# A change to a kernel

A Trainium2 kernel in raw Bass. Each change is traced through the code before it is run; then its result is given, and at the end why.

## The inputs

From the reference program:

~~~python
kernel_name = 'mk_adj_preln_d2_adj_256_c91f43'
~~~

The reference program's inputs, by name, type and shape:

~~~text
x: float32 [16, 1024, 256]
adj: int32 [16, 1024, 1024]
L0_gnn_a_0: float32 [256, 1]
L0_gnn_a_1: float32 [256, 1]
L0_gnn_a_2: float32 [256, 1]
L0_gnn_a_3: float32 [256, 1]
L1_gnn_W: float32 [4, 256, 64]
L1_gnn_a_src: float32 [4, 5, 64]
L1_gnn_a_dst: float32 [4, 5, 64]
L1_gnn_bias: float32 [4, 64]
L1_gnn_ln_gamma: float32 [4, 64]
L1_gnn_ln_beta: float32 [4, 64]
~~~

## The kernel

This version passes the check below. Parts that the changes do not touch are left out, as marked.

~~~python
from contextlib import ExitStack
import concourse.bass as bass
from concourse import mybir
ALU = mybir.AluOpType
ACT = mybir.ActivationFunctionType
F32 = mybir.dt.float32
# ... lines 7 to 12 stand in the diff
R = N // P
C = D // P
K0 = 4
# ... lines 16 to 25 stand in the diff
    def did(self, ins):
        ins.then_inc(self.sem, 1)
        self.n += 1
    def settle(self):
        self.eng.wait_ge(self.sem, self.start + self.n)
def constants(nc, ctx, ins):
    sb = lambda name, shape, dt: ctx.enter_context(nc.sbuf_tensor(name, shape, dt))
    sem = lambda name: ctx.enter_context(nc.semaphore(name))
    k = {
# ... lines 35 to 45 stand in the diff
        sm = lambda name: own.enter_context(nc.semaphore(name))
        attn_rows = tb("attn_rows", [2 * HT, E], F32)
        attn_cols = tb("attn_cols", [E, 2 * HT], F32)
        wT = tb("wT", [E, H, D], F32)
        rows = tb("rows", [1, 3, D], F32)
        ones = tb("ones", [1, P], F32)
        ps_wT = pb("ps_wT", [P, 2, 512])
        ps_wa = pb("ps_wa", [P, C, 2 * HT])
# ... lines 54 to 56 left out
        filled, ident_ready, turned, turned_out, folded, spread = (
            sm(n) for n in ("filled", "ident_ready", "turned", "turned_out", "folded", "spread"))
        block = own.enter_context(nc.Block())
        @block.sync
        def _(sp):
            for h in range(H):
                sp.dma_start(wa[:, :, h * E:(h + 1) * E],
                             ins["L1_gnn_W"][h].rearrange("(c p) e -> p c e", p=P)).then_inc(w_in, 16)
            for k_, name in enumerate(["L0_gnn_a_0", "L0_gnn_a_1", "L0_gnn_a_2", "L0_gnn_a_3"]):
                sp.dma_start(aT[:, :, k_:k_ + 1],
                             ins[name].rearrange("(c p) o -> p c o", p=P),
                             allow_slow_non_contiguous=True).then_inc(w_in, 16)
            sp.wait_ge(w_in, 16 * (H + K0))
        @block.scalar
        def _(act):
            for i, name in enumerate(["L1_gnn_a_src", "L1_gnn_a_dst"]):
                act.dma_start(attn_rows[i * HT:(i + 1) * HT, :],
                              ins[name].rearrange("h t e -> (h t) e")).then_inc(attn_in, 16)
            for i, name in enumerate(["L1_gnn_bias", "L1_gnn_ln_gamma", "L1_gnn_ln_beta"]):
                act.dma_start(rows[:, i, :], ins[name].rearrange("(o h) e -> o (h e)", o=1)).then_inc(rows_in, 16)
            act.wait_ge(rows_in, 48)
# ... lines 78 to 96 stand in the diff
                for c in range(C):
                    last = pe.transpose(ps_wT[0:E, h // 2, (h % 2) * D + c * P:(h % 2) * D + (c + 1) * P],
                                        wa[:, c, h * E:(h + 1) * E], ident[:])
# ... lines 100 to 106 stand in the diff
            pe.wait_ge(turned_out, 2)
            for c in range(C):
                for h in range(H):
                    for s in range(2):
                        col = s * HT + h * T1
                        last = pe.matmul(ps_wa[:, c, col:col + T1], wT[:, h, c * P:(c + 1) * P],
                                         attn_cols[:, col:col + T1], start=True, stop=True)
            last.then_inc(folded, 1)
        @block.vector
        def _(dve):
            dve.wait_ge(turned, 1)
            dve.tensor_copy(wT[:].rearrange("p (a b) d -> p a (b d)", a=2), ps_wT[0:E, :, :]).then_inc(turned_out, 1)
            dve.tensor_copy(attn_cols[:], ps_at[0:E, 0:2 * HT]).then_inc(turned_out, 1)
            dve.wait_ge(spread, 1)
            flat = bgb[:].rearrange("p a d -> p (a d)")
# ... lines 122 to 132 stand in the diff
        sem = lambda name: ctx.enter_context(nc.semaphore("g_" + name))
        xs = sb("xs", [P, R, D], F32)
        hs = sb("hs", [P, R, D], F32)
        hT = sb("hT", [P, C, N], F32)
        stats = sb("stats", [P, R, 6], F32)
        mv = sb("mv", [P, R, 2], F32)
        sd = sb("sd", [P, R], F32)
        rstd = sb("rstd", [P, R], F32)
        shift = sb("shift", [P, R], F32)
        adj_t = sb("adj_t", [P, N], I32)
        masks = sb("masks", [P, T1 + 1, N], U8)
        lhs = sb("lhs", [P, K0, C, P], F32)
        S = sb("S", [P, N], F32)
        tmp = sb("tmp", [P, N], F32)
        probs = sb("probs", [P, N], F32)
        pT = sb("pT", [P, R, P], F32)
        neg = sb("neg", [P, N], F32)
        nm = sb("nm", [P, 1], F32)
        rs = sb("rs", [P, 1], F32)
        rinv = sb("rinv", [P, 1], F32)
        hw = sb("hw", [P, R, WN], F32)
# ... lines 154 to 157 left out
        hst = sb("hst", [P, H, 6], F32)
# ... lines 159 to 164 left out
        x_in, adj_in, masked = sem("x_in"), sem("adj_in"), sem("masked")
        stats_ready, sd_ready, norm_ready, h_ready = sem("stats_ready"), sem("sd_ready"), sem("norm_ready"), sem("h_ready")
        hT_psum, hT_ready = sem("hT_psum"), sem("hT_ready")
        ln_step, t0_step, t1_step = sem("ln_step"), sem("t0_step"), sem("t1_step")
        lhs_ready, e_ready, e_copied, e_used = sem("lhs_ready"), sem("e_ready"), sem("e_copied"), sem("e_used")
        m_ready, p_ready, pt_psum, pt_ready = sem("m_ready"), sem("p_ready"), sem("pt_psum"), sem("pt_ready")
        o_ready, o_used = sem("o_ready"), sem("o_used")
        proj_ready, proj_used, row_ready, row_used = sem("proj_ready"), sem("proj_used"), sem("row_ready"), sem("row_used")
        src_ready, z_ready, z_used = sem("src_ready"), sem("z_ready"), sem("z_used")
# ... lines 174 to 180 stand in the diff
            nc.vector.wait_ge(signal, value)
            nc.vector.memset(idle[:], 0.0)
        def guarded(eng, body):
            if flag is None:
                body()
            else:
                need = eng.value_load(flag, min_val=0, max_val=1)
                with eng.If(need > 0):
                    body()
        @block.sync
        def _(sp):
            def body():
                with sp.Fori(0, B) as b:
                    sp.wait_ge(out_stored, b * (16 * R) + 1)
                    sp.dma_start(xs[:], x[b, :, :].rearrange("(r p) d -> p r d", p=P)).then_inc(x_in, 16)
                    for layer in range(2):
                        with sp.Fori(0, R) as t:
                            sp.wait_ge(masked, b * (2 * R) + layer * R + t + 1)
                            sp.dma_start(adj_t[:], adj[b, bass.ts(t, P), :]).then_inc(adj_in, 16)
                            if layer:
                                sp.wait_ge(out_ready, b * R + t + 1)
# ... lines 202 to 207 stand in the diff
                pe.wait_ge(h_ready, n)
                for r in range(R):
                    for c in range(C):
                        last = pe.transpose(ps_e[:, 2 * c + r // 4, (r % 4) * P:(r % 4 + 1) * P],
                                            hs[:, r, c * P:(c + 1) * P], ident[:])
                last.then_inc(hT_psum, 1)
            def transpose_p():
                for j in range(R):
                    last = pe.transpose(ps_t[:, j // 4, (j % 4) * P:(j % 4 + 1) * P],
# ... lines 217 to 222 stand in the diff
                        n = b * R + t
                        pe.wait_ge(hT_ready, b * 2 + 1)
                        pe.wait_ge(lhs_ready, n + 1)
                        for q in range(K0):
                            pe.wait_ge(e_used, n * K0 + max(q - 1, 0) + 1)
                            for half in range(2):
# ... lines 229 to 232 left out
                            last.then_inc(e_ready, 1)
                        pe.wait_ge(p_ready, n + 1)
                        transpose_p().then_inc(pt_psum, 1)
                        pe.wait_ge(pt_ready, n + 1)
# ... lines 237 to 239 left out
                        last.then_inc(o_ready, 1)
# ... lines 241 to 277 left out
        def _(act):
            def norm(n):
                act.wait_ge(stats_ready, n)
                act.activation(sd[:], mv[:, :, 1], ACT.Sqrt, bias=eps[:, 0:1]).then_inc(sd_ready, 1)
                act.wait_ge(norm_ready, n)
                for r in range(R):
                    last = act.activation(hs[:, r, :], xs[:, r, :], ACT.Relu,
                                          bias=shift[:, r:r + 1], scale=rstd[:, r:r + 1])
                last.then_inc(h_ready, 1)
            def body():
                with act.Fori(0, B) as b:
# ... lines 289 to 309 left out
                    with act.Fori(0, R) as t:
                        act.wait_ge(src_ready, b * R + t + 1)
                        for h in range(H):
                            n = b * (R * H) + t * H + h
                            for q in range(T1):
                                act.wait_ge(z_used, n * T1 + q + 1)
                                col = D + h * T1 + q
                                act.activation(tmp[:], dst[:, h * T1 + q, :], ACT.Identity,
                                               bias=hwt[:, col:col + 1]).then_inc(z_ready, 1)
# ... lines 319 to 328 left out
        def _(dve):
            def norm(n, first):
                s = Steps(dve, ln_step, first)
                for r in range(R):
                    last = dve.bn_stats(stats[:, r, :], xs[:, r, :])
                s.did(last)
                stand(s.sem, s.start + s.n)
                for r in range(R):
                    last = dve.bn_aggr(mv[:, r, :], stats[:, r, :])
                last.then_inc(stats_ready, 1)
                dve.wait_ge(sd_ready, n)
                s.did(dve.reciprocal(rstd[:], sd[:]))
                s.settle()
                dve.scalar_tensor_tensor(shift[:], mv[:, :, 0], -1.0, rstd[:], ALU.mult, ALU.mult).then_inc(norm_ready, 1)
                dve.wait_ge(hT_psum, n)
                for c in range(C):
                    last = dve.tensor_copy(hT[:, c, :], ps_e[:, 2 * c:2 * c + 2, :].rearrange("p a n -> p (a n)"))
                last.then_inc(hT_ready, 1)
                stand(hT_ready, n)
                assert s.n == LN_STEPS
            def body():
# ... lines 350 to 353 left out
                with dve.Fori(0, B) as b:
# ... lines 355 to 392 left out
                    with dve.Fori(0, R) as t:
# ... lines 394 to 429 left out
                        stand(s.sem, s.start + s.n)
# ... lines 431 to 439 left out
                        s.did(last)
                        s.settle()
                        s.did(dve.tensor_tensor(ot[:], ot[:], bgb[:, 1, :], ALU.mult))
                        s.settle()
                        s.did(dve.tensor_tensor(ot[:], ot[:], bgb[:, 2, :], ALU.add))
                        s.settle()
# ... lines 446 to 455 stand in the diff
    import numpy as _np
    import concourse.bacc as _bacc
    from concourse import mybir as _mybir
    from concourse.bass_utils import run_bass_kernel_spmd as _run
    nc = _bacc.Bacc("TRN2", target_bir_lowering=False, num_devices=1)
    arrays, aps = {}, {}
# ... lines 462 to 469 left out
~~~

## The check

Each version is built for the chip and then run in the instruction-level simulator with its race detector on. The run must end, and the outputs must be finite and agree with the reference within bounds. A version can fail by a data race, a semaphore race, a deadlock, NaN or inf, wrong values, a read of memory that it has not written, or a refusal by the build. The simulator fills memory that was never written with NaN and refuses most reads of bytes that still belong to an earlier tile.

## Change 1, to the kernel above

~~~diff
--- before.py
+++ after.py
@@ -7,6 +7,7 @@
 BF16 = mybir.dt.bfloat16
 I32 = mybir.dt.int32
 U8 = mybir.dt.uint8
+U32 = mybir.dt.uint32
 AX_X = mybir.AxisListType.X
 P = 128
 B, N, D = 16, 1024, 256
@@ -16,10 +17,19 @@
 H, E, T1 = 4, 64, 5
 HT = H * T1
 WN = D + 2 * HT
+WF = D + 2 * H
 LN_EPS = 1e-5
 HEAD_EPS = 1e-6
 SLOPE0, SLOPE1 = 0.2, 0.01
 NEG0, NEG1 = -9000000000000000.0, -1000000000.0
+BIG = 2.0 ** 90
+SPREAD = 60.0
+CAP = 64.0
+UNITS = R * H
+Q_RING = 4
+ADJ_RING = 2
+LIMIT = 2.0 ** 80
+UNIT_PLAN = [(0, 0, 0)] * 3 + [(0, 0, 4)] + [(3, 4, 0)] * 3 + [(3, 2, 2)]
 class Steps:
     def __init__(self, eng, sem, start=0):
         self.eng, self.sem, self.start, self.n = eng, sem, start, 0
@@ -35,11 +45,16 @@
         "ident": sb("ident", [P, P], F32),
         "aT": sb("aT", [P, C, K0], F32),
         "wa": sb("wa", [P, C, WN], F32),
-        "sel": sb("sel", [2 * HT, HT, P], F32),
         "bgb": sb("bgb", [P, 3, D], F32),
         "eps": sb("eps", [P, 2], F32),
+        "identb": sb("identb", [P, P], BF16),
+        "one": sb("one", [P, 1], F32),
+        "half": sb("half", [P, R * H], F32),
+        "pick": sb("pick", [3 * H, H, P], BF16),
+        "wf": sb("wf", [P, C, WF], F32),
     }
-    ident, aT, wa, sel, bgb, eps = (k[n] for n in ("ident", "aT", "wa", "sel", "bgb", "eps"))
+    identb, one, half, pick, wf = (k[n] for n in ("identb", "one", "half", "pick", "wf"))
+    ident, aT, wa, bgb, eps = (k[n] for n in ("ident", "aT", "wa", "bgb", "eps"))
     with ExitStack() as own:
         tb = lambda name, shape, dt: own.enter_context(nc.sbuf_tensor(name, shape, dt))
         pb = lambda name, shape: own.enter_context(nc.psum_tensor(name, shape, F32))
@@ -78,19 +93,24 @@
         @block.gpsimd
         def _(pool):
             pool.memset(ident[:], 0.0).then_inc(filled, 1)
-            pool.memset(sel[:], 0.0).then_inc(filled, 1)
             pool.memset(ones[:], 1.0).then_inc(filled, 1)
             pool.memset(eps[:, 0:1], LN_EPS).then_inc(filled, 1)
             pool.memset(eps[:, 1:2], HEAD_EPS).then_inc(filled, 1)
-            pool.wait_ge(filled, 5)
+            pool.memset(one[:], 1.0).then_inc(filled, 1)
+            pool.memset(half[:], -0.5).then_inc(filled, 1)
+            pool.memset(pick[:], 0.0).then_inc(filled, 1)
+            pool.wait_ge(filled, 7)
             pool.affine_select(out=ident[:], in_=ident[:], compare_op=ALU.not_equal, fill=1.0, base=0,
                                pattern=[[-1, P]], channel_multiplier=1).then_inc(ident_ready, 1)
-            pool.affine_select(out=sel[:], in_=sel[:], compare_op=ALU.not_equal, fill=1.0, base=-HT,
-                               pattern=[[-1, HT], [0, P]], channel_multiplier=1).then_inc(ident_ready, 1)
-            pool.wait_ge(ident_ready, 2)
+            pool.wait_ge(ident_ready, 1)
+            pool.tensor_copy(identb[:], ident[:]).then_inc(ident_ready, 1)
+            for part in range(3):
+                pool.affine_select(out=pick[:], in_=pick[:], compare_op=ALU.not_equal, fill=1.0, base=-part * H,
+                                   pattern=[[-1, H], [0, P]], channel_multiplier=1).then_inc(ident_ready, 1)
+                pool.wait_ge(ident_ready, 3 + part)
         @block.tensor
         def _(pe):
-            pe.wait_ge(ident_ready, 2)
+            pe.wait_ge(ident_ready, 1)
             pe.wait_ge(w_in, 16 * (H + K0))
             pe.wait_ge(attn_in, 32)
             for h in range(H):
@@ -100,7 +120,7 @@
             last = pe.transpose(ps_at[0:E, 0:2 * HT], attn_rows[:], ident[0:2 * HT, 0:2 * HT])
             last.then_inc(turned, 1)
             pe.wait_ge(rows_in, 48)
-            pe.wait_ge(filled, 5)
+            pe.wait_ge(filled, 7)
             flat = rows[:, :, :].rearrange("p a d -> p (a d)")
             pe.matmul(ps_rows[:, 0, :], ones[:], flat[:, 0:512], start=True, stop=True)
             pe.matmul(ps_rows[:, 1, 0:D], ones[:], flat[:, 512:768], start=True, stop=True).then_inc(spread, 1)
@@ -122,11 +142,16 @@
             dve.tensor_copy(flat[:, 0:512], ps_rows[:, 0, :])
             dve.tensor_copy(flat[:, 512:768], ps_rows[:, 1, 0:D])
             dve.wait_ge(folded, 1)
-            dve.tensor_copy(wa[:, :, D:WN], ps_wa[:])
+            dve.tensor_copy(wa[:, :, D:WN], ps_wa[:]).then_inc(folded, 1)
+            dve.wait_ge(folded, 2)
+            dve.tensor_copy(wf[:, :, 0:D], wa[:, :, 0:D])
+            for s in range(2):
+                dve.tensor_copy(wf[:, :, D + s * H:D + (s + 1) * H],
+                                wa[:, :, D + s * HT:D + (s + 1) * HT].rearrange("p c (h t) -> p c h t", h=H)[:, :, :, 0])
     return k
 def general_path(nc, k, ins, out, flag):
     x, adj = ins["x"], ins["adj"]
-    ident, aT, wa, sel, bgb, eps = (k[n] for n in ("ident", "aT", "wa", "sel", "bgb", "eps"))
+    ident, aT, wa, bgb, eps = (k[n] for n in ("ident", "aT", "wa", "bgb", "eps"))
     with ExitStack() as ctx:
         sb = lambda name, shape, dt: ctx.enter_context(nc.sbuf_tensor("g_" + name, shape, dt))
         pb = lambda name, shape: ctx.enter_context(nc.psum_tensor("g_" + name, shape, F32))
@@ -174,7 +199,9 @@
         m1_ready, p1_ready, pt1_psum, pt1_ready, o1_ready, o1_used = (
             sem(n) for n in ("m1_ready", "p1_ready", "pt1_psum", "pt1_ready", "o1_ready", "o1_used"))
         hst_ready, hsd_ready, out_ready, out_stored = sem("hst_ready"), sem("hsd_ready"), sem("out_ready"), sem("out_stored")
+        sel = sb("sel", [2 * HT, HT, P], F32)
         idle = sb("idle", [P, 1], F32)
+        sel_zero, sel_ready = sem("sel_zero"), sem("sel_ready")
         neg_ready = sem("neg_ready")
         block = ctx.enter_context(nc.Block())
         def stand(signal, value):
@@ -202,6 +229,14 @@
                                 sp.dma_start(out[b, bass.ts(t, P), :], ot[:]).then_inc(out_stored, 16)
                 sp.wait_ge(out_stored, 16 * R * B + 1)
             guarded(sp, body)
+        @block.gpsimd
+        def _(pool):
+            def body():
+                pool.memset(sel[:], 0.0).then_inc(sel_zero, 1)
+                pool.wait_ge(sel_zero, 1)
+                pool.affine_select(out=sel[:], in_=sel[:], compare_op=ALU.not_equal, fill=1.0, base=-HT,
+                                   pattern=[[-1, HT], [0, P]], channel_multiplier=1).then_inc(sel_ready, 1)
+            guarded(pool, body)
         @block.tensor
         def _(pe):
             def transpose_h(n):
@@ -217,6 +252,7 @@
                                         probs[:, j * P:(j + 1) * P], ident[:])
                 return last
             def body():
+                pe.wait_ge(sel_ready, 1)
                 with pe.Fori(0, B) as b:
                     transpose_h(b * 2 + 1)
                     with pe.Fori(0, R) as t:
@@ -446,10 +482,542 @@
                         dve.tensor_tensor(ot[:], ot[:], xs[:, bass.ts(t, 1), :].rearrange("p a d -> p (a d)"), ALU.add).then_inc(out_ready, 1)
                         assert s.n == T1_STEPS
             guarded(dve, body)
+def need(eng, signal, value):
+    if not isinstance(value, int) or value > 0:
+        eng.wait_ge(signal, value)
+def plain_path(nc, k, ins, out, flag):
+    x, adj = ins["x"], ins["adj"]
+    ident, identb, aT, wf, bgb, eps, one, half, pick = (
+        k[n] for n in ("ident", "identb", "aT", "wf", "bgb", "eps", "one", "half", "pick"))
+    with ExitStack() as ctx:
+        sb = lambda name, shape, dt=F32: ctx.enter_context(nc.sbuf_tensor("f_" + name, shape, dt))
+        pb = lambda name, shape, dt=F32: ctx.enter_context(nc.psum_tensor("f_" + name, shape, dt))
+        xs = [sb(f"xs{i}", [P, R, D]) for i in range(2)]
+        hs = [sb(f"hs{i}", [P, R, D]) for i in range(2)]
+        hT = sb("hT", [P, C, N])
+        ahT = sb("ahT", [P, C, N])
+        adj_t = [sb(f"adj{i}", [P, N], I32) for i in range(ADJ_RING)]
+        off = [sb(f"off{i}", [P, N], BF16) for i in range(ADJ_RING)]
+        mT = [sb(f"mT{i}", [P, R, N], BF16) for i in range(2)]
+        pos = sb("pos", [P, N])
+        ps = [sb(f"ps{i}", [P, N]) for i in range(2)]
+        rs = [sb(f"rs{i}", [P, 1]) for i in range(2)]
+        rinv = sb("rinv", [P, 1])
+        nm = sb("nm", [P, R])
+        pT = sb("pT", [P, R, P])
+        stats0, mv0, var0, rstd0, shift0 = sb("stats0", [P, R, 6]), sb("mv0", [P, R, 2]), sb("var0", [P, R]), sb("rstd0", [P, R]), sb("shift0", [P, R])
+        stats1, mv1, var1, rstd1, shift1 = sb("stats1", [P, R, 6]), sb("mv1", [P, R, 2]), sb("var1", [P, R]), sb("rstd1", [P, R]), sb("shift1", [P, R])
+        h1 = sb("h1", [P, R, D])
+        h1T = sb("h1T", [P, C, N])
+        hw = sb("hw", [P, R, WF])
+        hb = sb("hb", [P, R, H, E + 1])
+        ends = sb("ends", [P, 2 * H])
+        all_ends = sb("all_ends", [P, 2 * H])
+        argb, argu, argc = sb("argb", [P, R, H]), sb("argu", [P, R, H]), sb("argc", [P, R, H])
+        V, U, rest = sb("V", [P, R, H]), sb("U", [P, R, H]), sb("rest", [P, 2, R, H])
+        parts = sb("parts", [P, R, 3, H], BF16)
+        uT = sb("uT", [3 * H, N], BF16)
+        ub = [sb(f"ub{h}", [P, N]) for h in range(H)]
+        qs = [sb(f"qs{i}", [P, N]) for i in range(Q_RING)]
+        ninv = sb("ninv", [P, R])
+        y = sb("y", [P, R, D])
+        hst = sb("hst", [P, R * H, 6])
+        hsum, hdif, hm2, hsq, hvar, hve, hrstd = (sb(n, [P, R * H]) for n in ("hsum", "hdif", "hm2", "hsq", "hvar", "hve", "hrstd"))
+        xb = sb("xb", [P, R, D])
+        idle = sb("idle", [P, 1])
+        idle_p = sb("idle_p", [P, 1])
+        worst = sb("worst", [P, B])
+        spread = sb("spread", [P, B, H])
+        good = sb("good", [P, B * (H + 1)])
+        bad = sb("bad", [P, 2])
+        e_ps = pb("e_ps", [P, 2, 512])
+        t_ps = pb("t_ps", [P, 2, 512])
+        o_ps = pb("o_ps", [P, 512])
+        m_ps = pb("m_ps", [P, N], BF16)
+        n_ps = pb("n_ps", [P, 2, 512])
+        flat = lambda a: a.rearrange("p a n -> p (a n)")
+        num = lambda: n_ps[:, :, 0:4 * (E + 1)].rearrange("p a (r e) -> p a r e", r=4)
+        S = {n: ctx.enter_context(nc.semaphore("f_" + n)) for n in (
+            "x_in adj0_in adj1_in out_stored "
+            "e_ready mt_psum pt_psum o_ready hT_psum h1T_psum pj_ready ut_psum ub_psum unit_done "
+            "pos_ready mt_ready p_ready pt_ready h0_ready h1_ready hT_ready h1T_ready hw_ready ex_ready ut_ready ub_ready "
+            "t_ready x1_ready x1_step ln1_step st0_ready st1_ready sh0_ready sh1_ready ahT_ready ends_ready arg_ready parts_ready "
+            "q_ready head_step head_done y_ready hvar_ready yn_ready tail_step arg_step ln_step worst_ready good_step "
+            "off_ready var0_ready rstd0_ready var1_ready rstd1_ready all_ready hbias_ready hb_ready xb_ready "
+            "hve_ready hrstd_ready yg_ready out_ready bad_ready").split()}
+        block = ctx.enter_context(nc.Block())
+        def passes(eng, one_pass):
+            one_pass(0, 0, True, False, False, True)
+            one_pass(1, 1, True, True, False, True)
+            last = B - 2 if B % 2 == 0 else B - 1
+            if last > 2:
+                with eng.Fori(2, last, 2) as g:
+                    one_pass(g, 0, True, True, True, True)
+                    one_pass(g + 1, 1, True, True, True, True)
+            for g in range(max(last, 2), B + 2):
+                one_pass(g, g % 2, g < B, g <= B, True, g + 1 < B)
+        @block.sync
+        def _(sp):
+            def load_x(g, p):
+                need(sp, S["xb_ready"], g - 1)
+                need(sp, S["h1_ready"], g - 1)
+                sp.dma_start(xs[p][:], x[g, :, :].rearrange("(r p) d -> p r d", p=P)).then_inc(S["x_in"], 16)
+            def one_pass(g, p, do0, do1, do2, more):
+                for r in range(R):
+                    n = g * R + r
+                    if do0:
+                        need(sp, S["off_ready"], n - ADJ_RING + 1)
+                        sp.dma_start(adj_t[r % ADJ_RING][:], adj[g, r * P:(r + 1) * P, :]).then_inc(S[f"adj{r % ADJ_RING}_in"], 16)
+                    if r == 6 and more:
+                        load_x(g + 1, 1 - p)
+                    if r == 6 and do2:
+                        need(sp, S["out_ready"], g - 1)
+                        sp.dma_start(out[g - 2, :, :].rearrange("(r p) d -> p r d", p=P), y[:]).then_inc(S["out_stored"], 16)
+            load_x(0, 0)
+            passes(sp, one_pass)
+            sp.wait_ge(S["out_stored"], 16 * B)
+        @block.tensor
+        def _(pe):
+            def turn_h(g, p, c):
+                if c == 0:
+                    need(pe, S["h0_ready"], g + 1)
+                    need(pe, S["t_ready"], g * R)
+                else:
+                    need(pe, S["hT_ready"], g * C + 1)
+                    need(pe, S["ahT_ready"], g * C + 1)
+                for r in range(R):
+                    last = pe.transpose(e_ps[:, r // 4, (r % 4) * P:(r % 4 + 1) * P], hs[p][:, r, c * P:(c + 1) * P], ident[:])
+                last.then_inc(S["hT_psum"], 1)
+            def scores(g, p, r):
+                n = g * R + r
+                if r == 0:
+                    need(pe, S["hT_ready"], g * C + C)
+                    need(pe, S["ahT_ready"], g * C + C)
+                need(pe, S["t_ready"], n)
+                for half_ in range(2):
+                    cols = slice(half_ * 512, (half_ + 1) * 512)
+                    for c in range(C):
+                        pe.matmul(e_ps[:, half_, :], ahT[:, c, r * P:(r + 1) * P], hT[:, c, cols], start=(c == 0), stop=False)
+                    if half_ == 0:
+                        need(pe, S["off_ready"], n + 1)
+                    last = pe.matmul(e_ps[:, half_, :], identb[:], off[r % ADJ_RING][:, cols], start=False, stop=True)
+                last.then_inc(S["e_ready"], 1)
+                need(pe, S["mt_ready"], n)
+                if r == 4:
+                    need(pe, S["ut_ready"], g)
+                for j in range(R):
+                    last = pe.transpose(m_ps[:, j * P:(j + 1) * P], off[r % ADJ_RING][:, j * P:(j + 1) * P], identb[:])
+                last.then_inc(S["mt_psum"], 1)
+            def turn_p(m, r):
+                need(pe, S["p_ready"], m + 1)
+                need(pe, S["pt_ready"], m)
+                for j in range(R):
+                    last = pe.transpose(t_ps[:, j // 4, (j % 4) * P:(j % 4 + 1) * P], ps[r % 2][:, j * P:(j + 1) * P], ident[:])
+                last.then_inc(S["pt_psum"], 1)
+            def sum0(m, p):
+                need(pe, S["pt_ready"], m + 1)
+                need(pe, S["x1_ready"], m)
+                for j in range(R):
+                    last = pe.matmul(o_ps[:, 0:D], pT[:, j, :], hs[p][:, j, :], start=(j == 0), stop=(j == R - 1))
+                last.then_inc(S["o_ready"], 1)
+            def turn_h1(g, c):
+                if c == 0:
+                    need(pe, S["h1_ready"], g + 1)
+                    need(pe, S["head_done"], g * H)
+                else:
+                    need(pe, S["h1T_ready"], g * C + 1)
+                for r in range(R):
+                    last = pe.transpose(n_ps[:, r // 4, (r % 4) * P:(r % 4 + 1) * P], h1[:, r, c * P:(c + 1) * P], ident[:])
+                last.then_inc(S["h1T_psum"], 1)
+            def project(g):
+                need(pe, S["h1T_ready"], g * C + C)
+                for r in range(R):
+                    if r >= 2:
+                        need(pe, S["hw_ready"], g * R + r - 1)
+                    for c in range(C):
+                        last = pe.matmul(n_ps[:, r % 2, 0:WF], h1T[:, c, r * P:(r + 1) * P], wf[:, c, :],
+                                         start=(c == 0), stop=(c == C - 1))
+                    last.then_inc(S["pj_ready"], 1)
+            def spread_u(g, n):
+                need(pe, S["mt_ready"], n)
+                need(pe, S["parts_ready"], g + 1)
+                for r in range(R):
+                    last = pe.transpose(m_ps[0:3 * H, r * P:(r + 1) * P], parts[:, r, :, :].rearrange("p k h -> p (k h)"), identb[:])
+                last.then_inc(S["ut_psum"], 1)
+                need(pe, S["ut_ready"], g + 1)
+                need(pe, S["hw_ready"], g * R + R)
+                for h in range(H):
+                    if h:
+                        need(pe, S["ub_ready"], g * H + h)
+                    for half_ in range(2):
+                        last = pe.matmul(n_ps[:, half_, :], pick[:, h, :], uT[:, half_ * 512:(half_ + 1) * 512], start=True, stop=True)
+                    last.then_inc(S["ub_psum"], 1)
+            def unit(g, u):
+                h, j = u // R, u % R
+                need(pe, S["q_ready"], g * UNITS + u + 1)
+                if u == 0:
+                    need(pe, S["hb_ready"], g + 1)
+                    need(pe, S["ub_ready"], g * H + H)
+                if j == 0 and h:
+                    need(pe, S["head_done"], g * H + h)
+                for i in range(R):
+                    last = pe.matmul(num()[:, i // 4, i % 4, :], qs[u % Q_RING][:, i * P:(i + 1) * P], hb[:, j, h, :],
+                                     start=(j == 0 and i % 4 == 0), stop=(j == R - 1), skip_group_check=True)
+                last.then_inc(S["unit_done"], 1)
+            def one_pass(g, p, do0, do1, do2, more):
+                todo = list(range(UNITS)) if do1 else []
+                for r in range(R):
+                    n = g * R + r
+                    batch = UNIT_PLAN[r]
+                    if do0:
+                        scores(g, p, r)
+                    if do1 and r == 2:
+                        turn_h1(g - 1, 0)
+                    for _ in range(batch[0]):
+                        if todo: unit(g - 1, todo.pop(0))
+                    before = (do0 and r > 0) or (do1 and r == 0)
+                    if before:
+                        turn_p(n - 1, r - 1 if r else R - 1)
+                    if do1 and r == 2:
+                        turn_h1(g - 1, 1)
+                    for _ in range(batch[1]):
+                        if todo: unit(g - 1, todo.pop(0))
+                    if before:
+                        sum0(n - 1, p if r else 1 - p)
+                    if do1 and r == 2:
+                        project(g - 1)
+                    if do1 and r == 3:
+                        spread_u(g - 1, n + 1 if do0 else B * R)
+                    for _ in range(batch[2]):
+                        if todo: unit(g - 1, todo.pop(0))
+                assert not todo or not do1, todo
+                if more:
+                    turn_h(g + 1, 1 - p, 0)
+                    turn_h(g + 1, 1 - p, 1)
+            turn_h(0, 0, 0)
+            turn_h(0, 0, 1)
+            passes(pe, one_pass)
+        @block.scalar
+        def _(act):
+            def norm(g, xt, ht, shift_sig, done, rstd, shift, out_free, free_value):
+                need(act, shift_sig, g + 1)
+                need(act, out_free, free_value)
+                for r in range(R):
+                    last = act.activation(ht[:, r, :], xt[:, r, :], ACT.Relu, bias=shift[:, r:r + 1], scale=rstd[:, r:r + 1])
+                last.then_inc(done, 1)
+            def norm0(g, p):
+                norm(g, xs[p], hs[p], S["sh0_ready"], S["h0_ready"], rstd0, shift0, S["o_ready"], g * R - R)
+            def copy_hT(g, c):
+                need(act, S["hT_psum"], g * C + c + 1)
+                act.activation(hT[:, c, :], flat(e_ps[:]), ACT.Copy).then_inc(S["hT_ready"], 1)
+            def positive(n):
+                need(act, S["e_ready"], n + 1)
+                need(act, S["t_ready"], n)
+                act.activation(pos[:], flat(e_ps[:]), ACT.Relu, scale=4.0).then_inc(S["pos_ready"], 1)
+            def copy_pT(m):
+                need(act, S["pt_psum"], m + 1)
+                need(act, S["o_ready"], m)
+                act.activation(pT[:].rearrange("p j i -> p (j i)"), flat(t_ps[:]), ACT.Copy).then_inc(S["pt_ready"], 1)
+            def copy_mT(g, p, r):
+                need(act, S["mt_psum"], g * R + r + 1)
+                if r == 0:
+                    need(act, S["q_ready"], (g - 1) * UNITS)
+                act.activation(mT[p][:, :, r * P:(r + 1) * P], m_ps[:].rearrange("p (j i) -> p j i", j=R), ACT.Identity,
+                               bias=one[:], scale=1.0 / BIG).then_inc(S["mt_ready"], 1)
+            def exponent(n, r):
+                need(act, S["t_ready"], n + 1)
+                need(act, S["x1_ready"], n - 1)
+                act.activation(ps[r % 2][:], ps[r % 2][:], ACT.Exp, bias=nm[:, r:r + 1], scale=-1.0,
+                               accum_out=rs[r % 2][:]).then_inc(S["p_ready"], 1)
+            def copy_h1T(g, c):
+                need(act, S["h1T_psum"], g * C + c + 1)
+                act.activation(h1T[:, c, :], flat(n_ps[:]), ACT.Copy).then_inc(S["h1T_ready"], 1)
+            def copy_hw(g):
+                need(act, S["y_ready"], g)
+                need(act, S["hbias_ready"], g)
+                for r in range(R):
+                    need(act, S["pj_ready"], g * R + r + 1)
+                    act.activation(hw[:, r, :], n_ps[:, r % 2, 0:WF], ACT.Copy).then_inc(S["hw_ready"], 1)
+            def factors(g):
+                need(act, S["arg_ready"], g + 1)
+                need(act, S["unit_done"], g * UNITS)
+                act.activation(U[:], argc[:], ACT.Exp).then_inc(S["ex_ready"], 1)
+                act.activation(hb[:, :, :, E], argb[:], ACT.Exp).then_inc(S["ex_ready"], 1)
+                act.activation(V[:], argb[:], ACT.Exp, scale=-(1.0 - SLOPE1)).then_inc(S["ex_ready"], 1)
+            def copy_u(g):
+                need(act, S["ut_psum"], g + 1)
+                need(act, S["q_ready"], g * UNITS)
+                act.activation(uT[:], m_ps[0:3 * H, :], ACT.Copy).then_inc(S["ut_ready"], 1)
+                for h in range(H):
+                    need(act, S["ub_psum"], g * H + h + 1)
+                    act.activation(ub[h][:], flat(n_ps[:]), ACT.Copy).then_inc(S["ub_ready"], 1)
+            def one_pass(g, p, do0, do1, do2, more):
+                for r in range(R):
+                    n = g * R + r
+                    if do0:
+                        positive(n)
+                    if do1 and r == 2:
+                        copy_h1T(g - 1, 0)
+                    if do0:
+                        copy_mT(g, p, r)
+                    if (do0 and r > 0) or (do1 and r == 0):
+                        copy_pT(n - 1)
+                    if do1 and r == 2:
+                        copy_h1T(g - 1, 1)
+                    if do0:
+                        exponent(n, r)
+                    if do1 and r == 0:
+                        norm(g - 1, xs[1 - p], h1, S["sh1_ready"], S["h1_ready"], rstd1, shift1, S["h1T_psum"], (g - 1) * C)
+                    if do1 and r == 2:
+                        copy_hw(g - 1)
+                    if do1 and r == 3:
+                        factors(g - 1)
+                        copy_u(g - 1)
+                    if r == 5 and more:
+                        norm0(g + 1, 1 - p)
+                if more:
+                    copy_hT(g + 1, 0)
+                    copy_hT(g + 1, 1)
+            norm0(0, 0)
+            copy_hT(0, 0)
+            copy_hT(0, 1)
+            passes(act, one_pass)
+        @block.vector
+        def _(dve):
+            def stand(signal, value):
+                if isinstance(value, int):
+                    need(dve, signal, value)
+                else:
+                    dve.wait_ge(signal, value)
+                    dve.memset(idle[:], 0.0)
+            def stats(g, mvx, stx, rstd, shift, st_sig, rstd_sig, sh_sig, step, value):
+                stand(step, value)
+                for r in range(R):
+                    last = dve.bn_aggr(mvx[:, r, :], stx[:, r, :])
+                last.then_inc(st_sig, 1)
+                need(dve, rstd_sig, g + 1)
+                dve.scalar_tensor_tensor(shift[:], mvx[:, :, 0], -1.0, rstd[:], ALU.mult, ALU.mult).then_inc(sh_sig, 1)
+            def stats0_(g, p):
+                need(dve, S["x_in"], g * 16 + 16)
+                need(dve, S["h0_ready"], g)
+                for r in range(R):
+                    last = dve.bn_stats(stats0[:, r, :], xs[p][:, r, :])
+                last.then_inc(S["ln_step"], 1)
+                stats(g, mv0, stats0, rstd0, shift0, S["st0_ready"], S["rstd0_ready"], S["sh0_ready"], S["ln_step"], g + 1)
+            def scale_hT(g, c):
+                need(dve, S["hT_psum"], g * C + c + 1)
+                dve.tensor_scalar(ahT[:, c, :], flat(e_ps[:]), aT[:, c, 0:1], None, ALU.mult).then_inc(S["ahT_ready"], 1)
+            def leaky(n, r):
+                need(dve, S["pt_psum"], n - 1)
+                stand(S["pos_ready"], n + 1)
+                dve.tensor_tensor_reduce(ps[r % 2][:], flat(e_ps[:]), pos[:], -SLOPE0, 3.0e38, ALU.add, ALU.min,
+                                         nm[:, r:r + 1]).then_inc(S["t_ready"], 1)
+            def add0(m, p, r):
+                need(dve, S["p_ready"], m + 1)
+                dve.reciprocal(rinv[:], rs[r % 2][:]).then_inc(S["x1_step"], 1)
+                need(dve, S["o_ready"], m + 1)
+                need(dve, S["x1_step"], m + 1)
+                dve.scalar_tensor_tensor(xs[p][:, r, :], o_ps[:, 0:D], rinv[:], xs[p][:, r, :], ALU.mult, ALU.add)\
+                    .then_inc(S["x1_ready"], 1)
+                need(dve, S["x1_ready"], m + 1)
+                dve.bn_stats(stats1[:, r, :], xs[p][:, r, :]).then_inc(S["ln1_step"], 1)
+            def arguments(g):
+                need(dve, S["hw_ready"], g * R + R)
+                d = hw[:, :, D + H:WF]
+                dve.tensor_reduce(ends[:, 0:H], d.rearrange("p r h -> p h r"), AX_X, ALU.max)
+                dve.tensor_reduce(ends[:, H:2 * H], d.rearrange("p r h -> p h r"), AX_X, ALU.min, negate=True).then_inc(S["ends_ready"], 1)
+                need(dve, S["all_ready"], g + 1)
+                top = all_ends[:, 0:H].unsqueeze(1).broadcast_to([P, R, H])
+                dve.tensor_tensor(spread[:, bass.ds(g, 1), :].rearrange("p o h -> p (o h)"), all_ends[:, 0:H], all_ends[:, H:2 * H], ALU.add)\
+                    .then_inc(S["good_step"], 1)
+                dve.tensor_tensor(argb[:], d, top, ALU.subtract)
+                dve.tensor_tensor(argu[:], hw[:, :, D:D + H], top, ALU.add).then_inc(S["arg_step"], 1)
+                need(dve, S["arg_step"], g * 5 + 1)
+                dve.tensor_scalar(argc[:], argu[:], 1.0 - SLOPE1, CAP, ALU.mult, ALU.min).then_inc(S["arg_ready"], 1)
+            def split_u(g):
+                need(dve, S["ex_ready"], g * 3 + 3)
+                dve.tensor_copy(parts[:, :, 0, :], U[:]).then_inc(S["arg_step"], 1)
+                need(dve, S["arg_step"], g * 5 + 2)
+                dve.tensor_tensor(rest[:, 0], U[:], parts[:, :, 0, :], ALU.subtract).then_inc(S["arg_step"], 1)
+                need(dve, S["arg_step"], g * 5 + 3)
+                dve.tensor_copy(parts[:, :, 1, :], rest[:, 0]).then_inc(S["arg_step"], 1)
+                need(dve, S["arg_step"], g * 5 + 4)
+                dve.tensor_tensor(rest[:, 1], rest[:, 0], parts[:, :, 1, :], ALU.subtract).then_inc(S["arg_step"], 1)
+                need(dve, S["arg_step"], g * 5 + 5)
+                dve.tensor_copy(parts[:, :, 2, :], rest[:, 1]).then_inc(S["parts_ready"], 1)
+            def weigh(g, p, u):
+                h, j = u // R, u % R
+                if j == 0:
+                    need(dve, S["ub_ready"], g * H + h + 1)
+                if u == 0:
+                    need(dve, S["mt_ready"], g * R + R)
+                need(dve, S["unit_done"], g * UNITS + u - Q_RING + 1)
+                dve.scalar_tensor_tensor(qs[u % Q_RING][:], ub[h][:], V[:, j, h:h + 1], mT[p][:, j, :], ALU.max, ALU.mult)\
+                    .then_inc(S["q_ready"], 1)
+            def head(g, h):
+                need(dve, S["unit_done"], g * UNITS + (h + 1) * R)
+                dve.reciprocal(ninv[:].rearrange("p (a r) -> p a r", a=2), num()[:, :, :, E]).then_inc(S["head_step"], 1)
+                if h == 0:
+                    need(dve, S["out_stored"], g * 16)
+                need(dve, S["head_step"], g * H + h + 1)
+                dve.tensor_tensor(y[:, :, h * E:(h + 1) * E].rearrange("p (a r) e -> p a r e", a=2), num()[:, :, :, 0:E],
+                                  ninv[:].rearrange("p (a r) -> p a r", a=2).unsqueeze(3).broadcast_to([P, 2, 4, E]), ALU.mult)\
+                    .then_inc(S["head_done"], 1)
+            def add1(g):
+                need(dve, S["head_done"], g * H + H)
+                dve.scalar_tensor_tensor(y[:], y[:], 0.0, hw[:, :, 0:D], ALU.max, ALU.add).then_inc(S["y_ready"], 1)
+            def tail_stats(g):
+                need(dve, S["y_ready"], g + 1)
+                for i in range(R * H):
+                    last = dve.bn_stats(hst[:, i, :], y[:, i // H, (i % H) * E:(i % H + 1) * E])
+                last.then_inc(S["tail_step"], 1)
+                need(dve, S["tail_step"], g * 4 + 1)
+                dve.tensor_tensor(hsum[:], hst[:, :, 1], hst[:, :, 4], ALU.add)
+                dve.tensor_tensor(hdif[:], hst[:, :, 1], hst[:, :, 4], ALU.subtract)
+                dve.tensor_tensor(hm2[:], hst[:, :, 2], hst[:, :, 5], ALU.add).then_inc(S["tail_step"], 1)
+                need(dve, S["tail_step"], g * 4 + 2)
+                dve.scalar_tensor_tensor(hsq[:], hdif[:], 0.25, hdif[:], ALU.mult, ALU.mult).then_inc(S["tail_step"], 1)
+                need(dve, S["tail_step"], g * 4 + 3)
+                dve.scalar_tensor_tensor(hvar[:], hm2[:], 1.0 / E, hsq[:], ALU.mult, ALU.add).then_inc(S["hvar_ready"], 1)
+            def tail_norm(g):
+                wide = lambda a: a[:].unsqueeze(2).broadcast_to([P, R * H, E])
+                ye = y[:].rearrange("p r (h e) -> p (r h) e", h=H)
+                dve.scalar_tensor_tensor(ye, wide(hsum), -0.5, ye, ALU.mult, ALU.add).then_inc(S["tail_step"], 1)
+                need(dve, S["hrstd_ready"], g + 1)
+                need(dve, S["tail_step"], g * 4 + 4)
+                dve.tensor_tensor(ye, ye, wide(hrstd), ALU.mult).then_inc(S["yn_ready"], 1)
+            def one_pass(g, p, do0, do1, do2, more):
+                todo = list(range(UNITS)) if do1 else []
+                heads = []
+                def units(count):
+                    for _ in range(count):
+                        if not todo:
+                            return
+                        u = todo.pop(0)
+                        weigh(g - 1, 1 - p, u)
+                        if u % R == 1 and u > R:
+                            head(g - 1, u // R - 1)
+                for r in range(R):
+                    n = g * R + r
+                    batch = UNIT_PLAN[r]
+                    if do0:
+                        leaky(n, r)
+                    units(batch[0])
+                    if (do0 and r > 0) or (do1 and r == 0):
+                        add0(n - 1, p if r else 1 - p, r - 1 if r else R - 1)
+                    if do1 and r == 0:
+                        need(dve, S["h1_ready"], g - 1)
+                        stats(g - 1, mv1, stats1, rstd1, shift1, S["st1_ready"], S["rstd1_ready"], S["sh1_ready"], S["ln1_step"], g * R)
+                    if do2 and r == 0:
+                        tail_stats(g - 2)
+                    if do2 and r == 1:
+                        tail_norm(g - 2)
+                    if do1 and r == 2:
+                        arguments(g - 1)
+                    if do1 and r == 3:
+                        split_u(g - 1)
+                    units(batch[1])
+                    if r == 4 and more:
+                        stats0_(g + 1, 1 - p)
+                    units(batch[2])
+                if do0:
+                    stand(S["t_ready"], g * R + R)
+                    dve.tensor_reduce(worst[:, bass.ds(g, 1)], nm[:], AX_X, ALU.max, apply_absolute_value=True)\
+                        .then_inc(S["worst_ready"], 1)
+                if do1:
+                    head(g - 1, H - 1)
+                    add1(g - 1)
+                if more:
+                    scale_hT(g + 1, 0)
+                    scale_hT(g + 1, 1)
+            stats0_(0, 0)
+            scale_hT(0, 0)
+            scale_hT(0, 1)
+            passes(dve, one_pass)
+            dve.wait_ge(S["worst_ready"], B)
+            dve.wait_ge(S["good_step"], B)
+            dve.tensor_scalar(good[:, 0:B], worst[:], LIMIT, None, ALU.is_lt)
+            dve.tensor_scalar(good[:, B:], spread[:].rearrange("p g h -> p (g h)"), SPREAD, None, ALU.is_le).then_inc(S["good_step"], 1)
+            dve.wait_ge(S["good_step"], B + 1)
+            dve.tensor_reduce(bad[:, 0:1], good[:], AX_X, ALU.min).then_inc(S["good_step"], 1)
+            dve.wait_ge(S["good_step"], B + 2)
+            dve.tensor_scalar(bad[:, 0:1], bad[:, 0:1], -1.0, 1.0, ALU.mult, ALU.add).then_inc(S["good_step"], 1)
+            dve.wait_ge(S["bad_ready"], 1)
+            dve.tensor_copy(flag, bad[0:1, 1:2])
+        @block.gpsimd
+        def _(pool):
+            def stand(signal, value):
+                if isinstance(value, int):
+                    need(pool, signal, value)
+                else:
+                    pool.wait_ge(signal, value)
+                    pool.tensor_tensor(idle_p[:], one[:], one[:], ALU.add)
+            def inverse_root(g, var, eps_col, signal, ve, ve_ready, out_, ready, n):
+                need(pool, signal, g + 1)
+                pool.tensor_tensor(ve[:], var, eps[:, eps_col:eps_col + 1].broadcast_to([P, n]), ALU.add).then_inc(ve_ready, 1)
+                need(pool, ve_ready, g + 1)
+                pool.tensor_tensor(out_[:], ve[:], half[:, 0:n], ALU.pow).then_inc(ready, 1)
+            def root0(g):
+                inverse_root(g, mv0[:, :, 1], 0, S["st0_ready"], var0, S["var0_ready"], rstd0, S["rstd0_ready"], R)
+            def missing(n, g, r):
+                need(pool, S["mt_psum"], n - ADJ_RING + 1)
+                stand(S[f"adj{r % ADJ_RING}_in"], g * (16 * R // ADJ_RING) + (r // ADJ_RING + 1) * 16)
+                pool.tensor_scalar(off[r % ADJ_RING][:], adj_t[r % ADJ_RING][:].bitcast(U32), BIG, -BIG, ALU.mult, ALU.add)\
+                    .then_inc(S["off_ready"], 1)
+            by_head = lambda a: a.rearrange("p r (h e) -> p r h e", h=H)
+            over_rows = lambda i: bgb[:, i, :].unsqueeze(1).broadcast_to([P, R, D])
+            def ends_all(g):
+                stand(S["ends_ready"], g + 1)
+                pool.partition_all_reduce(all_ends[:], ends[:], P, bass.bass_isa.ReduceOp.max).then_inc(S["all_ready"], 1)
+            def add_bias(g):
+                need(pool, S["unit_done"], g * UNITS)
+                need(pool, S["hw_ready"], g * R + R)
+                pool.tensor_tensor(hb[:, :, :, 0:E], by_head(hw[:, :, 0:D]), by_head(over_rows(0)), ALU.add).then_inc(S["hbias_ready"], 1)
+            def weigh_h(g):
+                need(pool, S["ex_ready"], g * 3 + 2)
+                need(pool, S["hbias_ready"], g + 1)
+                pool.tensor_tensor(hb[:, :, :, 0:E], hb[:, :, :, 0:E], hb[:, :, :, E:E + 1].broadcast_to([P, R, H, E]), ALU.mult)\
+                    .then_inc(S["hb_ready"], 1)
+            def residual(g, p):
+                need(pool, S["out_ready"], g)
+                need(pool, S["x1_ready"], g * R + R)
+                pool.tensor_tensor(xb[:], xs[p][:], over_rows(2), ALU.add).then_inc(S["xb_ready"], 1)
+            def tail(g):
+                need(pool, S["yn_ready"], g + 1)
+                pool.tensor_tensor(y[:], y[:], over_rows(1), ALU.mult).then_inc(S["yg_ready"], 1)
+                need(pool, S["yg_ready"], g + 1)
+                need(pool, S["xb_ready"], g + 1)
+                pool.tensor_tensor(y[:], y[:], xb[:], ALU.add).then_inc(S["out_ready"], 1)
+            def one_pass(g, p, do0, do1, do2, more):
+                for r in range(R):
+                    n = g * R + r
+                    if do0 and (r + 1 < R or more):
+                        missing(n + 1, g if r + 1 < R else g + 1, (r + 1) % R)
+                    if do1 and r == 0:
+                        inverse_root(g - 1, mv1[:, :, 1], 0, S["st1_ready"], var1, S["var1_ready"], rstd1, S["rstd1_ready"], R)
+                    if do2 and r == 0:
+                        inverse_root(g - 2, hvar[:], 1, S["hvar_ready"], hve, S["hve_ready"], hrstd, S["hrstd_ready"], R * H)
+                    if do2 and r == 1:
+                        tail(g - 2)
+                    if do1 and r == 2:
+                        ends_all(g - 1)
+                        add_bias(g - 1)
+                    if do1 and r == 3:
+                        weigh_h(g - 1)
+                        residual(g - 1, 1 - p)
+                    if more and r == 4:
+                        root0(g + 1)
+            root0(0)
+            missing(0, 0, 0)
+            passes(pool, one_pass)
+            pool.wait_ge(S["good_step"], B + 3)
+            pool.partition_all_reduce(bad[:, 1:2], bad[:, 0:1], P, bass.bass_isa.ReduceOp.max).then_inc(S["bad_ready"], 1)
 def program(nc, ins, out):
     with ExitStack() as ctx:
         k = constants(nc, ctx, ins)
-        general_path(nc, k, ins, out, None)
+        flag = ctx.enter_context(nc.sbuf_tensor("flag", [1, 1], I32))[:]
+        plain_path(nc, k, ins, out, flag)
+        general_path(nc, k, ins, out, flag)
 _INS = ["x", "adj", "L0_gnn_a_0", "L0_gnn_a_1", "L0_gnn_a_2", "L0_gnn_a_3", "L1_gnn_W", "L1_gnn_a_src",
         "L1_gnn_a_dst", "L1_gnn_bias", "L1_gnn_ln_gamma", "L1_gnn_ln_beta"]
 def kernel(**inputs):
~~~

### Trace

1. The hunks in order.
   - Constants: new dtype U32, `WF`=264, `Q_RING`=4, `ADJ_RING`=2, `UNITS`=32, and `UNIT_PLAN` with eight triples.
   - `constants` buffers: `sel` goes; `identb`, `one`, `half`, `pick`, `wf` come.
   - Pool block: `filled` now counts to 7; `ident_ready` counts to 5.
   - PE waits: `ident_ready` 1 and `filled` 7.
   - DVE block: `folded` rises to 2, and `wf` is built.
   - `general_path`: `sel` moves here, with `sel_zero`, `sel_ready`, a Pool block and a PE wait.
   - `plain_path`: new, all five engines, five PSUM tensors, 63 semaphores.
   - `program`: a `flag` tensor; the plain path runs first, then the guarded general path.

2. Constants, Pool. The memsets are ident, ones, two eps columns, one, half and pick: seven increments, and `pool.wait_ge(filled, 7)` matches. Could PE's `wait_ge(ident_ready, 1)` be met by something other than ident? Pool waits for 1 before issuing the `identb` copy, so the first increment is always ident's. The `pick` selects start after `filled` 7, and each is followed by a wait for `3 + part`: identb makes 2, part 0 makes 3, part 1 makes 4. Closed by those waits.

3. Constants, DVE. `folded` reaches 1 from PE. Only after `dve.wait_ge(folded, 1)` does the DVE copy raise it to 2, so the two increments cannot be mixed. `wf` then reads eight of `wa` columns 256 to 295, written by that copy, and 0 to 255, loaded by DMA. PE waited for `w_in` before `folded`, which orders the load. Closed.

4. General path `sel`. Memset, then `wait_ge(sel_zero, 1)`, then the select, then PE's `wait_ge(sel_ready, 1)`. Closed. How `guarded` behaves across the blocks on the lines left out is not shown.

5. Space. Constants per partition: 512+32+2368+3072+8+256+4+128+1024+2112 = 9516, plus 4 for flag. Plain path:
   - xs and hs 32768, hT and ahT 16384, adj 8192, off 4096, mT 32768: 94208.
   - pos 4096, ps 8192, rs/rinv/nm 44, pT 4096: 110636.
   - Two statistics sets 704, h1 and h1T 16384, hw 8448, hb 8320: 144492.
   - ends pair 64, arguments 384, V/U/rest 512, parts 192, uT 2048: 147692.
   - ub and qs 32768, ninv 32, y 8192, hst 768, seven of 128 = 896, xb 8192, last small ones 656: 199196.
   The sum is 208716 bytes. The Trainium skill's SBUF page gives about 208 KiB usable, 212992 bytes, so it fits with about 4 KiB for padding. PSUM: e_ps 2 banks, t_ps 2, o_ps 1, m_ps 1 (1024 bf16 elements), n_ps 2: exactly 8.

6. The SP rings. DMA n into `adj_t[n % 2]` waits for `off_ready` n-1, so off(n-2) has consumed that buffer. Pool waits for 64·g + 16·(r//2+1): for g=0, r=3 that is 32, the second load of adj1. One load is in flight per semaphore. `load_x(g)` waits for `xb_ready` g-1 and `h1_ready` g-1, the last readers of the same parity. Closed.

7. PSUM sharing at the prologue. PE's `turn_h(0,0,0)` fills `e_ps` and raises `hT_psum`. ACT's `copy_hT` and DVE's `scale_hT` both wait only for `hT_psum` 1 and then read `e_ps`. Does anything order the two reads? Nothing printed does. The skill's PSUM page says ACT and DVE reads of the same bank and quadrant collide, reads against reads included. It depends on timing, and reads alone change no bytes; whether the detector reports this pair is not shown. It stays a possible B.

8. Pass 0, layer 0 only (`do1` false). `todo` is empty. At r=1, PE issues scores(1), turn_p(0), sum0(0). DVE issues leaky(1), then add0(0). ACT issues positive(1), copy_mT, copy_pT(0), exponent(1). sum0(0) needs `pt_ready` 1 from copy_pT(0); add0(0) needs `o_ready` 1. Scores(2) needs `t_ready` 2, from leaky(1). No cycle; without units the pass runs.

9. Pass 1, `do0` and `do1` true, r=0 to 3. `UNIT_PLAN` gives no units for r=0, 1, 2. At r=2 DVE runs `arguments(0)`, waiting for `hw_ready` 8. PE's `project(0)` follows sum0(9), which needs no DVE work beyond add0(8) of r=1. ACT's `copy_hw(0)` supplies `hw_ready`. At r=3 `split_u` raises `parts_ready`, PE's `spread_u` follows, and ACT's `copy_u` raises `ub_ready`. Plan entry (0,0,4): DVE weighs u=0..3 and PE issues unit 0..3, both last in the trip. weigh(0) needs `mt_ready` 8 and `ub_ready` 1; unit(0) needs `hb_ready` 1 and `ub_ready` 4. These are supplied by Pool and ACT without needing later DVE work. At the end of r=3, `q_ready` is heading for 4.

10. Pass 1, r=4, n=12, plan entry (3,4,0). PE's order of issue:
   - scores(12);
   - `batch[0]`: unit(0,4), unit(0,5), unit(0,6);
   - turn_p(11);
   - `batch[1]`: unit(0,7) to unit(0,10);
   - `sum0(n - 1, ...)`, that is sum0(11).
   DVE's order:
   - leaky(12);
   - `units(batch[0])`: weigh 4, 5, 6;
   - `add0(n - 1, ...)`, that is add0(11);
   - `units(batch[1])`: weigh 7 to 10.
   Do the second batches sit on the same side of the layer-0 sum on the two engines? They do not.

11. Values for that trip. unit(0,7) carries `need(pe, S["q_ready"], g * UNITS + u + 1)` = 8. DVE has incremented `q_ready` four times at r=3 and three times in `batch[0]`: 7. The eighth comes from weigh(7), which follows add0(11) in DVE's stream. add0(11) carries `need(dve, S["o_ready"], m + 1)` = 12. Sums 0 to 10 give 11; the twelfth comes from sum0(11), which follows unit(0,7) in PE's stream.

12. Can either wait be passed? `q_ready` is raised only in `weigh`, and `o_ready` only in `sum0`. The skill's TensorE page says that MATMULs stay in program order and only LDWEIGHTS is pulled ahead, so sum0(11) cannot overtake. The VectorE queue is strict FIFO, so weigh(7) cannot overtake add0(11). PE waits for 8 at 7, DVE waits for 12 at 11, for ever. The cycle is independent of timing and data, since `passes` always calls `one_pass(1, 1, True, True, False, True)`.

13. A second cycle of the same kind. unit 24 (h=3, j=0) is in PE's r=6 `batch[1]` and waits for `head_done` 3. head(2) runs after weigh(25), in DVE's r=7, behind leaky(15), which needs scores(15), behind unit 24. This would also stop, but it comes later.

14. Remaining places, briefly. `tail_step` is raised four times per g and waited for at 4g+1 to 4g+4; `arg_step` five per g; `good_step` B, then three more, and Pool waits for B+3. These counts agree. head(g,0) waits for `out_stored` 16·g, issued by SP at r=6 without needing later DVE work.

15. Weighing. The prologue read pair in step 7 comes earlier but is only a possible report. The cycle in steps 10 to 12 is certain on every schedule, at pass 1, r=4. No printed line gives a build refusal for space or banks. The forecast is a hang, with PE at unit 7 and DVE at add0(11).

Verdict before the run: it deadlocks (chance of passing: 3 in 100).

### Result

The version failed with a data race.

~~~text
PsumBankConflict: PSUM bank conflict (core 0): Activation READ(f_e_ps) and the earlier DVE READ(f_e_ps) both use PSUM bank 0, partitions 0-31, and nothing orders them: the earlier instruction is DVE instruction #26 and engine Activation is only synchronized with DVE instructions through #25.
Prior Instruction I-5761 : DVE TensorScalarPtr wait:S[f_hT_psum]>=1 out=[dt.float32@f_ahT_set:[[2048, 128], [1, 1024]]] in=[dt.float32@f_e_ps_set:[[1024, 128], [1, 1024]], dt.float32@aT_set:[[8, 128], [1, 1]]] op0=AluOpType.mult reverse0=False op1=AluOpType.bypass reverse1=False apply_transpose=False is_tensor_scalar_addr=False is_scalar_tensor_tensor=False is_tensor_tensor_scan=False negate_second_output=False  update:S[f_ahT_ready]++1
Current Instruction I-4728 : ACT Activation wait:S[f_hT_psum]>=1 out=[dt.float32@f_hT_set:[[2048, 128], [1, 1024]]] in=[dt.float32@f_e_ps_set:[[1024, 128], [1, 1024]], 0, 1, 0] func=ActivationFunctionType.Copy  update:S[f_hT_ready]++1
~~~

## Trying a fix

Step 7 found it: DVE's `scale_hT` (earlier, #26) and ACT's `copy_hT` both wait `f_hT_psum` >= 1 and read `e_ps`; Activation knows DVE through #25 only. A repair can order the reads. Steps 10 to 13 name two hidden cycles that need breaking too.

~~~diff
--- before.py
+++ after.py
@@ -30,5 +30,5 @@
 ADJ_RING = 2
 LIMIT = 2.0 ** 80
-UNIT_PLAN = [(0, 0, 0)] * 3 + [(0, 0, 4)] + [(3, 4, 0)] * 3 + [(3, 2, 2)]
+UNIT_PLAN = [(0, 0, 0)] * 3 + [(0, 0, 4)] + [(3, 4, 0)] * 2 + [(3, 3, 0), (3, 3, 2)]
 class Steps:
     def __init__(self, eng, sem, start=0):
@@ -681,8 +681,8 @@
                     if do1 and r == 2:
                         turn_h1(g - 1, 1)
+                    if before:
+                        sum0(n - 1, p if r else 1 - p)
                     for _ in range(batch[1]):
                         if todo: unit(g - 1, todo.pop(0))
-                    if before:
-                        sum0(n - 1, p if r else 1 - p)
                     if do1 and r == 2:
                         project(g - 1)
@@ -806,5 +806,5 @@
                 stats(g, mv0, stats0, rstd0, shift0, S["st0_ready"], S["rstd0_ready"], S["sh0_ready"], S["ln_step"], g + 1)
             def scale_hT(g, c):
-                need(dve, S["hT_psum"], g * C + c + 1)
+                need(dve, S["hT_ready"], g * C + c + 1)
                 dve.tensor_scalar(ahT[:, c, :], flat(e_ps[:]), aT[:, c, 0:1], None, ALU.mult).then_inc(S["ahT_ready"], 1)
             def leaky(n, r):
~~~

`hT_ready` puts DVE's read after ACT's, and `turn_h` already waits for both. With `sum0` before `batch[1]`, PE and DVE share one order. The plan still totals 4+7+7+6+8 = 32, and units 24 and 25 now share the r=7 batch, so head(2) precedes nothing it needs. No space changes. The risk is a further fault in `plain_path`, never run past its prologue, or in left-out lines. Chance of passing: 63 in 100.

The patched version failed with a data race.

~~~text
RaceCondition: Single-core race (core 0)
WRITE(f_idle_p) without proper synchronization with prior op WRITE(f_idle_p) which is Pool instruction #60, but this WRITE is only synchronized with Pool instructions through #58.
Prior Instruction I-7800 :  PL TensorTensor wait:S[f_adj1_in]>=R[Pool_tmp_7786] out=[dt.float32@f_idle_p_set:[[1, 128], [1, 1]]] in=[dt.float32@one_set:[[1, 128], [1, 1]], dt.float32@one_set:[[1, 128], [1, 1]]] op=AluOpType.add 
Current Instruction I-7803 :  PL TensorTensor wait:S[f_ends_ready]>=R[Pool_Pool_passes_fori_7758_i_snap_7761] out=[dt.float32@f_idle_p_set:[[1, 128], [1, 1]]] in=[dt.float32@one_set:[[1, 128], [1, 1]], dt.float32@one_set:[[1, 128], [1, 1]]] op=AluOpType.add 
~~~

### A second try, on top of the first

The first fault is gone: the run passed the prologue and pass 1, where the cycles stood, and reached the `passes` loop. A race that they hid now shows on Pool. With a register value, Pool's `stand` writes `idle_p`. Instruction #60 is the write in `missing`, behind `f_adj1_in`; the current one is in `ends_all`, behind `f_ends_ready`. At r=2 only `off` stands between them, and Pool has confirmed itself through #58 only, by count the `yg_ready` multiply of `tail`. Change 1's shared `idle_p` set this off. The next `missing`, and those at r=4, 6 and 7, repeat the slip: `mt_psum` proves only off(n-2). Each write needs proof that the last one landed. Separate columns serve `ends_all`, whose previous write `hbias_ready` proves; `off_ready` n serves `missing`.

~~~diff
--- before.py
+++ after.py
@@ -526,5 +526,5 @@
         xb = sb("xb", [P, R, D])
         idle = sb("idle", [P, 1])
-        idle_p = sb("idle_p", [P, 1])
+        idle_p = sb("idle_p", [P, 2])
         worst = sb("worst", [P, B])
         spread = sb("spread", [P, B, H])
@@ -947,10 +947,10 @@
         @block.gpsimd
         def _(pool):
-            def stand(signal, value):
+            def stand(signal, value, col):
                 if isinstance(value, int):
                     need(pool, signal, value)
                 else:
                     pool.wait_ge(signal, value)
-                    pool.tensor_tensor(idle_p[:], one[:], one[:], ALU.add)
+                    pool.tensor_tensor(idle_p[:, col:col + 1], one[:], one[:], ALU.add)
             def inverse_root(g, var, eps_col, signal, ve, ve_ready, out_, ready, n):
                 need(pool, signal, g + 1)
@@ -962,5 +962,6 @@
             def missing(n, g, r):
                 need(pool, S["mt_psum"], n - ADJ_RING + 1)
-                stand(S[f"adj{r % ADJ_RING}_in"], g * (16 * R // ADJ_RING) + (r // ADJ_RING + 1) * 16)
+                need(pool, S["off_ready"], n)
+                stand(S[f"adj{r % ADJ_RING}_in"], g * (16 * R // ADJ_RING) + (r // ADJ_RING + 1) * 16, 0)
                 pool.tensor_scalar(off[r % ADJ_RING][:], adj_t[r % ADJ_RING][:].bitcast(U32), BIG, -BIG, ALU.mult, ALU.add)\
                     .then_inc(S["off_ready"], 1)
@@ -968,5 +969,5 @@
             over_rows = lambda i: bgb[:, i, :].unsqueeze(1).broadcast_to([P, R, D])
             def ends_all(g):
-                stand(S["ends_ready"], g + 1)
+                stand(S["ends_ready"], g + 1, 1)
                 pool.partition_all_reduce(all_ends[:], ends[:], P, bass.bass_isa.ReduceOp.max).then_inc(S["all_ready"], 1)
             def add_bias(g):
~~~

off(n-1) follows the last column 0 write on Pool, so `off_ready` n proves that write landed. Only Pool raises this count, n times before the wait, so it cannot block. Column 1 is written once a pass, and `weigh_h` waits for the `add_bias` behind it. The extra column costs 4 bytes a partition. DVE's `idle` writes are each ordered by `t_ready`, the step counts or the `rstd` waits. Later passes, the ending and the numbers remain untried. Chance of passing: 70 in 100.

The patched version passed the check.

The run confirms the three mends of the first try and the Pool wait and separate columns of the second together; no hunk was tested alone, and the patched version was not run on a chip. The patch orders the two `e_ps` reads and removes both cycles. As far as the printed lines show, its `idle_p` mend serves the check alone: both writes store the same sum, `one[:]` plus `one[:]`. It gives up the overlap of the two `e_ps` reads, and units between `turn_p` and `sum0`. The second try's "r=4, 6 and 7" omits r=0, where the `missing` of a later loop pass repeats the slip; `off_ready` covers it too.

## Why change 1 failed

The Trainium skill's PSUM page gives the deciding rule: two engines must not access one bank and quadrant at once, reads against reads included. PE's waits on `hT_ready` and `ahT_ready` order only the next overwrite of `e_ps`, not its two reads. Before the change, the printed transposed copy in `norm` had one reader: DVE alone copied `ps_e` into `hT`.

The second fault has its own rule: on Pool too, the check wants the earlier of two writes to the same bytes proven complete before the later one, and program order alone did not satisfy it. The kernel before the change had no `idle_p`. No printed line reads `idle_p`, so that race carries no value into the output.

A chip would be harmed where the `e_ps` reads overlap. The page measured ScalarE and VectorE reads of one bank and quadrant raising `PSUM_COLLISION`, with colliding readers mostly returning wrong data.

The trace in hindsight. Step 7 found the exact pair and cited the rule, then left it as "a possible B" because "reads alone change no bytes". The same page says that colliding reads return wrong data. The report turns on a missing order, not on timing, so the report is certain in the prologue, before pass 0. Step 15 therefore ranked the faults wrongly.

The cycle of steps 10 to 12 holds on recount: `q_ready` stands at 7 where `unit(0,7)` needs 8, and `o_ready` at 11 where `add0(11)` needs 12. Step 13's cycle holds too. The run of change 1 reached neither; the patched version has neither, since `sum0` now stands before `batch[1]` and units 24 and 25 share one batch.

No step looked at Pool's `stand`. Its repeated write of `idle_p` races in the loop passes, where the wait value comes from a register. Passes 0 and 1 take the integer branch, which writes nothing.

To carry over. When two engines access the same PSUM bank and quadrant, two reads included, look for a wait that orders the two accesses; a shared wait on one earlier count does not. If there is none, and no draining barrier such as a Block exit stands between them either, rank that conflict ahead of any deadlock in a later pass. Then, where one engine writes the same scratch bytes again, in a loop or from a second place in the code, look for a wait that proves the earlier write complete.
